# A change to a kernel

A Trainium2 kernel in Tile for eight cores. Each change is traced through the code before it is run; then its result is given, and at the end why.

## The inputs

From the reference program:

~~~python
kernel_name = 'mk_seq_postln_d1_jaxref_r4_ed1e14'
~~~

The reference program's inputs, by name, type and shape, before any split over the cores:

~~~text
L0_attn_x: bfloat16 [8, 512, 256]
L0_attn_Wqkv: bfloat16 [256, 768]
L0_attn_Wout: bfloat16 [256, 256]
L0_ffn_w1_w: bfloat16 [1024, 256]
L0_ffn_w1_s: bfloat16 [1024]
L0_ffn_w2_w: bfloat16 [1024, 256]
L0_ffn_w2_s: bfloat16 [1024]
L0_ffn_h1_w: bfloat16 [1024, 1024]
L0_ffn_h1_s: bfloat16 [1024]
L0_ffn_h2_w: bfloat16 [1024, 1024]
L0_ffn_h2_s: bfloat16 [1024]
L0_ffn_w3_w: bfloat16 [256, 1024]
L0_ffn_w3_s: bfloat16 [256]
~~~

## The kernel

This version passes the check below.

~~~python
import numpy as np
import ml_dtypes
from concourse import mybir, bass
from concourse.libnrt import PhysicalAddress, get_dma_mask_from_physical, logical_to_physical_core_id
BF = mybir.dt.bfloat16
F32 = mybir.dt.float32
ET = mybir.EngineType
AF = mybir.ActivationFunctionType
OP = mybir.AluOpType
def input_shard_spec():
    return {"L0_attn_x": (("core_a", "core_b", "hbm"), None, None)}
def _tables():
    r = np.arange(128) % 32
    d = r % 16
    theta = 1.0 / 10000.0 ** ((d % 8) / 8.0)
    ang = np.arange(512)[None, :] * theta[:, None]
    sign = np.where(d >= 8, -1.0, 1.0)[:, None]
    trig = np.where((r < 16)[:, None], np.cos(ang), sign * np.sin(ang))
    fold = np.zeros((128, 128))
    for g in range(4):
        for o in range(32):
            dd = o if o < 16 else (o - 16 + 8) % 16
            fold[32 * g + dd, 32 * g + o] = 1.0
            fold[32 * g + 16 + (dd + 8) % 16, 32 * g + o] = 1.0
    k, q = np.arange(128)[:, None], np.arange(128)[None, :]
    masks = np.concatenate([q >= k, q < k], axis=1).astype(np.float64)
    return np.concatenate([trig[:, 0:128], fold, np.eye(128), trig[:, 128:], masks], axis=1).astype(ml_dtypes.bfloat16)
def kernel(tc, ins, outs):
    nc = tc.nc
    out = outs[0]
    x = ins["L0_attn_x"]
    consts = nc.inline_tensor(_tables(), name="attn_tables")
    with (
        tc.sbuf_pool(name="w", bufs=1) as wp,
        tc.sbuf_pool(name="work", bufs=4) as sb,
        tc.psum_pool(name="ps_a", bufs=8) as ps_a,
    ):
        cst = wp.tile([128, 768], BF, name="cst")
        cmask = wp.tile([128, 256], BF, name="cmask")
        wq = wp.tile([128, 2, 256], BF, name="wq")
        wk = wp.tile([128, 2, 256], BF, name="wk")
        wv = wp.tile([128, 2, 256], BF, name="wv")
        wout = wp.tile([128, 2, 256], BF, name="wout")
        srow = wp.tile([32, 128], BF, name="srow")
        s3b = wp.tile([128, 256], BF, name="s3b")
        xT = [wp.tile([128, 2, 128], BF, name=f"xT{c}") for c in range(4)]
        w1T = wp.tile([128, 2, 1024], BF, name="w1T")
        w2T = wp.tile([128, 2, 1024], BF, name="w2T")
        h1T = [wp.tile([128, 8, 512], BF, name=f"h1T{i}") for i in range(2)]
        h2T = [wp.tile([128, 8, 512], BF, name=f"h2T{i}") for i in range(2)]
        w3T = wp.tile([128, 8, 256], BF, name="w3T")
        recv = wp.tile([128, 7, 4, 256], BF, name="recv")
        wq_v = ins["L0_attn_Wqkv"].rearrange("(k p) c -> p k c", p=128)
        nc.gpsimd.dma_start(out=wk[:], in_=wq_v[:, :, 256:512])
        nc.sync.dma_start_transpose(xT[0][:], x[0, 0:128])
        nc.scalar.dma_start(out=cst[:, 0:384], in_=consts[:, 0:384])
        nc.gpsimd.dma_start(out=wq[:], in_=wq_v[:, :, 0:256])
        nc.sync.dma_start_transpose(xT[1][:], x[0, 128:256])
        nc.scalar.dma_start(out=cst[:, 384:768], in_=consts[:, 384:768])
        nc.scalar.dma_start(out=wv[:], in_=wq_v[:, :, 512:768])
        nc.sync.dma_start_transpose(xT[2][:], x[0, 256:384])
        nc.sync.dma_start_transpose(xT[3][:], x[0, 384:512])
        nc.gpsimd.dma_start(out=cmask[:], in_=consts[:, 768:1024])
        nc.gpsimd.dma_start(out=wout[:], in_=ins["L0_attn_Wout"].rearrange("(k p) c -> p k c", p=128))
        for i, n in enumerate(("w1", "w2", "h1", "h2")):
            nc.gpsimd.dma_start(out=srow[8 * i : 8 * i + 8, :], in_=ins[f"L0_ffn_{n}_s"].rearrange("(o p) -> o p", p=128))
        nc.gpsimd.dma_start(out=s3b[:], in_=ins["L0_ffn_w3_s"].rearrange("(a c) -> a c", a=1).broadcast_to([128, 256]))
        nc.sync.dma_start_transpose(w1T[:], ins["L0_ffn_w1_w"][:])
        nc.sync.dma_start_transpose(w2T[:], ins["L0_ffn_w2_w"][:])
        for w, n in ((h1T, "h1"), (h2T, "h2")):
            for i in range(2):
                nc.sync.dma_start_transpose(w[i][:], ins[f"L0_ffn_{n}_w"][512 * i : 512 * i + 512, :])
        nc.sync.dma_start_transpose(w3T[:], ins["L0_ffn_w3_w"][:])
        fold, ident = cst[:, 128:256], cst[:, 256:384]
        trig = [cst[:, c : c + 128] for c in (0, 384, 512, 640)]
        zero = wp.tile([128, 512], BF, name="zero")
        nc.vector.memset(zero[:], 0.0)
        mhalf = wp.tile([128, 1], F32, name="mhalf")
        nc.vector.memset(mhalf[:], -0.5)
        eps = wp.tile([128, 1], F32, name="eps")
        nc.vector.memset(eps[:], 1e-5)
        ones = wp.tile([128, 1], BF, name="ones")
        nc.vector.memset(ones[:], 1.0)
        one = wp.tile([128, 1], F32, name="one")
        nc.vector.memset(one[:], 1.0)
        warm = wp.tile([128, 2], F32, name="warm")
        nc.scalar.activation(warm[:, 0:1], one[:], AF.Exp)
        nc.gpsimd.tensor_tensor(warm[:, 1:2], one[:], mhalf[:], OP.pow)
        def spin():
            p = ps_a.tile([128, 512], F32, name="pa")
            nc.tensor.matmul(p[:], zero[:, 0:128], zero[:], start=True, stop=True)
        def preload(i):
            nc.scalar.activation(warm[:, 0:1], one[:], (AF.Silu, AF.Gelu)[i])
        for i in range(6):
            spin()
        vone = [wp.tile([128, 16, 17], BF, name=f"vone{c}") for c in range(4)]
        for c in range(4):
            nc.vector.memset(vone[c][:, :, 16:17], 1.0)
        wdup = [[wp.tile([128, 16, 2, 16], BF, name=f"wdup{w}{k}") for k in range(2)] for w in range(2)]
        for which in (1, 0):
            for k in range(2):
                src = (wq, wk)[which][:, k].rearrange("p (h o d) -> p h o d", o=1, d=16).broadcast_to([128, 16, 2, 16])
                nc.vector.tensor_copy(wdup[which][k][:], src)
        qf, kf, kc, pend = {}, {}, {}, {}
        def halves(split):
            return (slice(0, 2), slice(2, 4)) if split else (slice(0, 4),)
        def project(which, c):
            ps = [ps_a.tile([128, 4, 128], F32, name="pa") for _ in halves(which and c == 0)]
            for t in range(4):
                p = ps[t * len(ps) // 4]
                for k in range(2):
                    nc.tensor.matmul(p[:, t], wdup[which][k][:, 4 * t : 4 * t + 4], xT[c][:, k], start=k == 0, stop=k == 1)
            pend["qk"[which], c] = ps
        def rotate(which, c):
            d = wp.tile([128, 4, 128], BF, name=f"{'qk'[which]}c{c}")
            ps = pend.pop(("qk"[which], c))
            for ts in halves(which and c == 0):
                p = ps[ts.start // 2] if len(ps) > 1 else ps[0]
                tr = trig[c].rearrange("p (o q) -> p o q", o=1).broadcast_to([128, ts.stop - ts.start, 128])
                nc.vector.tensor_tensor(d[:, ts], p[:, ts], tr, OP.mult)
            (qf, kc)[which][c] = d
        def fold_keys(c):
            ps = [ps_a.tile([128, 4, 128], F32, name="pa") for _ in halves(c == 0)]
            for p, ts in zip(ps, halves(c == 0)):
                nc.tensor.matmul(p[:, ts], fold, kc[c][:, ts], start=True, stop=True)
            pend["f", c] = ps
        def fold_copy(c, vec):
            d = wp.tile([128, 4, 128], BF, name=f"kf{c}")
            for p, ts in zip(pend.pop(("f", c)), halves(c == 0)):
                (nc.vector.tensor_copy if vec else nc.scalar.copy)(d[:, ts], p[:, ts])
            kf[c] = d
        def values(c):
            p = ps_a.tile([128, 16, 16], F32, name="pa")
            for k in range(2):
                nc.tensor.matmul(p[:], xT[c][:, k], wv[:, k], start=k == 0, stop=k == 1)
            pend["v", c] = p
        def values_copy(c):
            nc.vector.tensor_copy(vone[c][:, :, 0:16], pend.pop(("v", c))[:])
        x1 = [wp.tile([128, 256], BF, name=f"x1_{c}") for c in range(4)]
        x1T = [wp.tile([128, 2, 256], BF, name=f"x1T{c}") for c in range(2)]
        pts = {}
        def scores(qb, kb):
            s = [ps_a.tile([128, 4, 128], F32, name="pa") for j in range(4)]
            for t in range(4):
                for j in range(4):
                    r = slice(32 * j, 32 * j + 32)
                    nc.tensor.matmul(s[j][:, t], kf[kb][r, t], qf[qb][r, t], start=True, stop=True)
            pend["s", qb, kb] = s
        def exps(qb, kb, jp):
            s = pend["s", qb, kb]
            pt = sb.tile([128, 2, 4, 128], BF, name="pt", bufs=14)
            for jj in range(2):
                nc.scalar.activation(pt[:, jj], s[2 * jp + jj][:], AF.Exp, scale=0.25)
            pts[(qb, kb, jp)] = pt
        def mask(qb, kb, jp, vec):
            ptv = pts[(qb, kb, jp)][:].rearrange("p a b q -> p (a b) q")
            if vec:
                m = cmask[:, 0:128] if qb == kb else cmask[:, 128:256]
                mb = m.rearrange("p (o q) -> p o q", o=1).broadcast_to([128, 8, 128])
                nc.vector.tensor_tensor(ptv, ptv, mb, OP.mult)
            elif qb == kb:
                nc.gpsimd.affine_select(ptv, ptv, [[0, 8], [1, 128]], OP.is_ge, 0.0, base=0, channel_multiplier=-1)
            else:
                nc.gpsimd.affine_select(ptv, ptv, [[0, 8], [-1, 128]], OP.is_gt, 0.0, base=0, channel_multiplier=1)
        def stats(h, root):
            st = sb.tile([128, 6], F32, name="lnst")
            nc.vector.bn_stats(st[:], h)
            mv = sb.tile([128, 2], F32, name="lnmv")
            nc.vector.bn_aggr(mv[:], st[:])
            sd = sb.tile([128, 1], F32, name="lnsd")
            if not root:
                nc.vector.tensor_scalar(sd[:], mv[:, 1:2], 1e-5, None, OP.add)
            return h, mv, sd
        def invert(s, root):
            h, mv, sd = s
            rs = sb.tile([128, 1], F32, name="lnrs")
            if root:
                nc.scalar.activation(sd[:], mv[:, 1:2], AF.Sqrt, bias=eps[:])
                nc.vector.reciprocal(rs[:], sd[:])
            else:
                nc.gpsimd.tensor_tensor(rs[:], sd[:], mhalf[:], OP.pow)
            return h, mv, rs
        def standardize(s, dst):
            h, mv, rs = s
            nc.vector.tensor_scalar(dst, h, mv[:, 0:1], rs[:], OP.subtract, OP.mult)
        po, ots, lns = {}, {}, {}
        rden = wp.tile([128, 4, 16, 1], F32, name="rden")
        okay = wp.tile([128, 64], BF, name="okay")
        flag = wp.tile([1, 1], mybir.dt.int32, name="flag")
        def in_range():
            rf = rden[:].rearrange("p a h o -> p (a h o)")
            c = sb.tile([128, 64], F32, name="clamped")
            nc.vector.tensor_scalar(c[:], rf, 1e-30, 1e25, OP.max, OP.min)
            nc.vector.tensor_tensor(okay[:], c[:], rf, OP.is_equal)
        def count():
            p = ps_a.tile([1, 64], F32, name="pa")
            nc.tensor.matmul(p[:], ones[:], okay[:], start=True, stop=True)
            pend["n"] = p
        def total():
            f = sb.tile([1, 1], F32, name="count")
            nc.vector.tensor_reduce(f[:], pend.pop("n")[:], mybir.AxisListType.X, OP.add)
            nc.vector.tensor_copy(flag[:], f[:])
        def exact(qb):
            o = ps_a.tile([128, 16, 17], F32, name="pa")
            kbs = [kb for kb in (qb - 1, qb) if kb >= 0]
            n = len(kbs)
            for h in range(16):
                t, r = h // 4, slice(32 * (h % 4), 32 * (h % 4) + 32)
                s = ps_a.tile([128, n, 128], F32, name="pa")
                for i, kb in enumerate(kbs):
                    nc.tensor.matmul(s[:, i], qf[qb][r, t], kf[kb][r, t], start=True, stop=True)
                sm = sb.tile([128, n, 128], F32, name="sm", bufs=2)
                nc.scalar.copy(sm[:], s[:])
                for i, kb in enumerate(kbs):
                    if kb == qb:
                        nc.gpsimd.affine_select(sm[:, i], sm[:, i], [[-1, 128]], OP.is_ge, -3e38, base=0, channel_multiplier=1)
                    else:
                        nc.gpsimd.affine_select(sm[:, i], sm[:, i], [[1, 128]], OP.is_gt, -3e38, base=0, channel_multiplier=-1)
                m = sb.tile([128, 1], F32, name="rowmax", bufs=2)
                nc.vector.tensor_reduce(m[:], sm[:].rearrange("p a k -> p (a k)"), mybir.AxisListType.X, OP.max)
                nm = sb.tile([128, 1], F32, name="negmax", bufs=2)
                nc.vector.tensor_scalar(nm[:], m[:], -0.25, None, OP.mult)
                e = sb.tile([128, n, 128], BF, name="pn", bufs=2)
                nc.scalar.activation(e[:], sm[:], AF.Exp, bias=nm[:], scale=0.25)
                tp = ps_a.tile([128, n, 128], BF, name="pa")
                for i in range(n):
                    nc.tensor.transpose(tp[:, i], e[:, i], ident)
                pe_t = sb.tile([128, n, 128], BF, name="pnt", bufs=2)
                nc.vector.tensor_copy(pe_t[:], tp[:])
                for i, kb in enumerate(kbs):
                    nc.tensor.matmul(o[:, h], pe_t[:, i], vone[kb][:, h], start=i == 0, stop=i == n - 1)
            pend["o", qb] = o
        def weigh(qb):
            o = ps_a.tile([128, 16, 17], F32, name="pa")
            kbs = [kb for kb in (qb - 1, qb) if kb >= 0]
            for h in range(16):
                t, j = h // 4, h % 4
                for i, kb in enumerate(kbs):
                    nc.tensor.matmul(o[:, h], pts[(qb, kb, j // 2)][:, j % 2, t], vone[kb][:, h], start=i == 0, stop=i == len(kbs) - 1)
            pend["o", qb] = o
        def normalize(qb):
            o = pend.pop(("o", qb))
            rd = rden[:, qb]
            nc.vector.reciprocal(rd, o[:, :, 16:17])
            on = sb.tile([128, 16, 16], BF, name="on")
            nc.vector.tensor_tensor(on[:], o[:, :, 0:16], rd.broadcast_to([128, 16, 16]), OP.mult)
            po[qb] = on
        def flip(qb):
            ot_p = ps_a.tile([128, 2, 128], BF, name="pa")
            onf = po[qb][:].rearrange("p h d -> p (h d)")
            for k in range(2):
                nc.tensor.transpose(ot_p[:, k], onf[:, 128 * k : 128 * k + 128], ident)
            pend["t", qb] = ot_p
        def flip_copy(qb):
            ot = sb.tile([128, 2, 128], BF, name="ot")
            nc.vector.tensor_copy(ot[:], pend.pop(("t", qb))[:])
            ots[qb] = ot
        def outproj(qb):
            pr = ps_a.tile([128, 256], F32, name="pa")
            for i in range(2):
                nc.tensor.matmul(pr[:, 128 * i : 128 * i + 128], xT[qb][:, i], ident, start=True, stop=False)
                for k in range(2):
                    nc.tensor.matmul(pr[:, 128 * i : 128 * i + 128], ots[qb][:, k], wout[:, k, 128 * i : 128 * i + 128], start=False, stop=k == 1)
            pend["p", qb] = pr
        def stats1(qb):
            lns[qb] = stats(pend.pop(("p", qb))[:], False)
        def invert1(qb):
            lns[qb] = invert(lns[qb], False)
        def norm1(qb):
            standardize(lns.pop(qb), x1[qb][:])
        def flip_x1(qb):
            xp = ps_a.tile([128, 2, 128], BF, name="pa")
            for k in range(2):
                nc.tensor.transpose(xp[:, k], x1[qb][:, 128 * k : 128 * k + 128], ident)
            pend["x", qb] = xp
        def flip_x1_copy(qb):
            nc.vector.tensor_copy(x1T[qb // 2][:, :, 128 * (qb % 2) : 128 * (qb % 2) + 128], pend.pop(("x", qb))[:])
        g0 = wp.tile([128, 8, 512], BF, name="g0")
        g1 = wp.tile([128, 8, 512], BF, name="g1")
        g2 = wp.tile([128, 8, 512], BF, name="g2")
        w3s = wp.tile([128, 8, 256], BF, name="w3s")
        y = [wp.tile([128, 256], BF, name=f"y{i}") for i in range(4)]
        sc = wp.tile([128, 32], F32, name="sc")
        s1h = wp.tile([128, 8], F32, name="s1h")
        s12 = wp.tile([128, 8], F32, name="s12")
        def scales():
            pst = ps_a.tile([128, 32], BF, name="pa")
            nc.tensor.transpose(pst[:], srow[:], ident[0:32, 0:32])
            pend["c"] = pst
        def scales_copy():
            nc.vector.tensor_copy(sc[:], pend.pop("c")[:])
            nc.vector.tensor_scalar(s1h[:], sc[:, 0:8], 0.5, None, OP.mult)
            nc.vector.tensor_tensor(s12[:], s1h[:], sc[:, 8:16], OP.mult)
        def gated(hf, o):
            oc = slice(128 * o, 128 * o + 128)
            p = ps_a.tile([128, 2, 256], F32, name="pa")
            for i, w in enumerate((w1T, w2T)):
                for k in range(2):
                    nc.tensor.matmul(p[:, i], w[:, k, oc], x1T[hf][:, k], start=k == 0, stop=k == 1)
            pend["g", hf, o] = p
        def activate(hf, o):
            a = sb.tile([128, 256], F32, name="ga", bufs=8)
            fn, s = (AF.Tanh, s1h) if hf else (AF.Silu, sc)
            nc.scalar.activation(a[:], pend["g", hf, o][:, 0], fn, scale=s[:, o : o + 1])
            pend["a", hf, o] = a
        def product(hf, o):
            u = sb.tile([128, 256], F32, name="gu", bufs=8)
            nc.vector.scalar_tensor_tensor(u[:], pend["a", hf, o][:], 1.0, pend["g", hf, o][:, 0], OP.add, OP.mult)
            pend["a", hf, o] = u
        def gate(hf, o):
            a, s = pend.pop(("a", hf, o)), s12[:, o : o + 1] if hf else sc[:, 8 + o : 9 + o]
            nc.vector.scalar_tensor_tensor(g0[:, o, 256 * hf : 256 * hf + 256], pend.pop(("g", hf, o))[:, 1], s, a[:], OP.mult, OP.mult)
        def hidden(tk, o, w, src, p=None):
            oc = slice(128 * (o % 4), 128 * (o % 4) + 128)
            if p is None:
                p = ps_a.tile([128, tk.stop - tk.start], F32, name="pa")
            for k in range(8):
                nc.tensor.matmul(p[:], w[o // 4][:, k, oc], src[:, k, tk], start=k == 0, stop=k == 7)
            pend["h", tk.start, o] = p
        def gelu(tk, o, dst, sofs):
            nc.scalar.activation(dst[:, o, tk], pend.pop(("h", tk.start, o))[:], AF.Gelu, scale=sc[:, sofs + o : sofs + o + 1])
        def layer(tk, os, w, src, dst, sofs):
            for o in os:
                hidden(tk, o, w, src)
                gelu(tk, o, dst, sofs)
        lo, hi, both = slice(0, 256), slice(256, 512), slice(0, 512)
        def final(qb):
            hf, c = qb // 2, 128 * (qb % 2)
            p = ps_a.tile([128, 256], F32, name="pa")
            for i in range(2):
                nc.tensor.matmul(p[:, 128 * i : 128 * i + 128], x1T[hf][:, i, c : c + 128], ident, start=True, stop=False)
                for k in range(8):
                    nc.tensor.matmul(p[:, 128 * i : 128 * i + 128], g2[:, k, 128 * qb : 128 * qb + 128], w3s[:, k, 128 * i : 128 * i + 128], start=False, stop=k == 7)
            pend["y", qb] = p
        def stats2(qb, root):
            lns[qb] = stats(pend.pop(("y", qb))[:], root)
        def invert2(qb, root):
            lns[qb] = invert(lns[qb], root)
        def norm2(qb):
            standardize(lns.pop(qb), y[qb][:])
        steps = {
            "K": (lambda c: project(1, c), lambda c: []),
            "Q": (lambda c: project(0, c), lambda c: []),
            "k": (lambda c: rotate(1, c), lambda c: [f"K{c}"]),
            "q": (lambda c: rotate(0, c), lambda c: [f"Q{c}"]),
            "F": (fold_keys, lambda c: [f"k{c}"]),
            "f": (lambda c: fold_copy(c, c > 0), lambda c: [f"F{c}"]),
            "V": (values, lambda c: []),
            "v": (values_copy, lambda c: [f"V{c}"]),
            "S": (scores, lambda q, k: [f"f{k}", f"q{q}"]),
            "E": (exps, lambda q, k, j: [f"S{q}{k}"]),
            "D": (lambda q, k, j: mask(q, k, j, True), lambda q, k, j: [f"E{q}{k}{j}"]),
            "P": (lambda q, k, j: mask(q, k, j, False), lambda q, k, j: [f"E{q}{k}{j}"]),
            "W": (weigh, lambda q: [f"m{q}{k}{j}" for k in (q - 1, q) if k >= 0 for j in (0, 1)] + [f"v{k}" for k in (q - 1, q) if k >= 0]),
            "w": (normalize, lambda q: [f"W{q}"]),
            "T": (flip, lambda q: [f"w{q}"]),
            "t": (flip_copy, lambda q: [f"T{q}"]),
            "O": (outproj, lambda q: [f"t{q}"]),
            "o": (stats1, lambda q: [f"O{q}"]),
            "r": (invert1, lambda q: [f"o{q}"]),
            "A": (norm1, lambda q: [f"r{q}"]),
            "X": (flip_x1, lambda q: [f"A{q}"]),
            "x": (flip_x1_copy, lambda q: [f"X{q}"]),
            "B": (lambda _: in_range(), lambda _: [f"w{c}" for c in range(4)]),
            "N": (lambda _: count(), lambda _: ["B0"]),
            "n": (lambda _: total(), lambda _: ["N0"]),
            "Y": (preload, lambda i: []),
            "Z": (spin, lambda: []),
            "C": (lambda _: scales(), lambda _: []),
            "c": (lambda _: scales_copy(), lambda _: ["C0"]),
            "G": (gated, lambda h, o: [f"x{2 * h}", f"x{2 * h + 1}"]),
            "s": (activate, lambda h, o: [f"G{h}{o}", "c0"]),
            "u": (product, lambda h, o: [f"s{h}{o}"]),
            "h": (gate, lambda h, o: [f"u{h}{o}" if h else f"s{h}{o}"]),
            "H": (lambda h, o: hidden((lo, hi)[h], o, h1T, g0), lambda h, o: [f"h{h}{k}" for k in range(8)]),
            "L": (lambda h, o: gelu((lo, hi)[h], o, g1, 16), lambda h, o: [f"H{h}{o}"]),
        }
        pe = "K0 Q0 F0 K1 S00 Q1 F1 V0 K2 Q2 S11 V1 F2 S10 W0 K3 Q3 S22 T0 F3 V2 O0 S21 W1 C0 Z Z T1 V3 S33 X0 O1 Z S32 Z W2 Z Z X1 Z T2 G00 O2 G01 W3 G02 G03 X2 G04 T3 G05 G06 N0 G07 O3 Z H00 H01 H02 X3 H03 G10 G11 H04 G12 G13 H05 G14 G15 H06 G16 G17 H07"
        act = "f0 E000 E001 E110 E111 E100 E101 E220 E221 E210 E211 E330 E331 E320 E321 Y0 s00 s01 s02 s03 s04 s05 s06 s07 Y1 L00 L01 L02 L03 s10 s11 L04 s12 s13 L05 s14 s15 L06 s16 s17 L07"
        dve = "k0 q0 k1 q1 f1 v0 D000 k2 q2 v1 f2 w0 k3 q3 t0 f3 v2 o0 w1 A0 c0 t1 x0 D211 o1 v3 D331 A1 w2 x1 t2 o2 h00 h01 w3 A2 h02 x2 h03 t3 B0 h04 h05 h06 n0 h07 o3 A3 x3 u10 u11 h10 u12 h11 u13 h12 u14 h13 u15 h14 u16 h15 u17 h16 h17"
        pool = "P001 P110 P111 P100 P101 P220 r0 P221 P210 P330 r1 P320 P321 r2 r3"
        lists, done = [q.split() for q in (pe, act, dve, pool)], set()
        with tc.manual_schedule(engines={ET.PE, ET.Activation, ET.DVE, ET.Pool}):
            while any(lists):
                moved = False
                for q in lists:
                    while q:
                        fn, need = steps[q[0][0]]
                        a = [int(i) for i in q[0][1:]]
                        if not all(n in done for n in need(*a)):
                            break
                        fn(*a)
                        done.add("m" + q[0][1:] if q[0][0] in "DP" else q[0])
                        q.pop(0)
                        moved = True
                assert moved, lists
            nc.gpsimd.tensor_tensor(w3s[:], w3T[:], s3b[:].rearrange("p (o c) -> p o c", o=1).broadcast_to([128, 8, 256]), OP.mult)
            layer(hi, range(8), h1T, g0, g1, 16)
            layer(both, range(2), h2T, g1, g2, 24)
            for o in (2, 3):
                hidden(both, o, h2T, g1)
            open_o = {o: pend["h", 0, o] for o in (2, 3)}
            good = nc.values_load(flag[:], engines=[ET.PE, ET.Activation, ET.DVE, ET.Pool])
            with tc.If(good != 8192, preferred_fallthrough_block=True):
                for c in range(4):
                    exact(c)
                    for fn in (normalize, flip, flip_copy, outproj, stats1, invert1, norm1, flip_x1, flip_x1_copy):
                        fn(c)
                for hf in range(2):
                    for o in range(8):
                        gated(hf, o)
                        activate(hf, o)
                        if hf:
                            product(hf, o)
                        gate(hf, o)
                layer(both, range(8), h1T, g0, g1, 16)
                layer(both, range(2), h2T, g1, g2, 24)
                for o in (2, 3):
                    hidden(both, o, h2T, g1, open_o[o])
            for o in (2, 3):
                gelu(both, o, g2, 24)
            nc.gpsimd.tensor_copy(recv[:, 0, 0, 0:1], g2[:, 3, 0:1])
            layer(lo, range(4, 8), h2T, g1, g2, 24)
            for qb in (0, 1):
                final(qb)
                stats2(qb, False)
                invert2(qb, False)
                norm2(qb)
            layer(hi, range(4, 8), h2T, g1, g2, 24)
            nc.scalar.activation(warm[:, 0:1], one[:], AF.Sqrt)
            final(2)
            stats2(2, True)
            invert2(2, True)
            shift = sb.tile([128, 1], F32, name="shift")
            nc.vector.scalar_tensor_tensor(shift[:], lns[2][1][:, 0:1], -1.0, lns[2][2][:], OP.mult, OP.mult)
            final(3)
            stats2(3, True)
            h, mv, rs = lns.pop(2)
            nc.scalar.activation(y[2][:], h, AF.Identity, bias=shift[:], scale=rs[:])
            invert2(3, True)
            norm2(3)
        o_v = out[:, :, :].rearrange("b (t p) c -> b p t c", p=128)
        with tc.collective(replica_groups=[list(range(8))], shared_outs=[recv[:]], sems=4) as cc:
            for arm in tc.SwitchCoreId([ET.Pool, ET.SP]):
                rank = arm.logical % 8
                if rank == 0:
                    cc.wait_entry_barrier(synchronizes=[recv[:]])
                    total = 0
                    for r in range(1, 8):
                        ph = logical_to_physical_core_id(arm.logical + r, arm.node_id_4, trn_type="TRN2")
                        total += get_dma_mask_from_physical(ph, arm.pa.phys).bit_count()
                    for t in range(4):
                        nc.sync.dma_start(out=o_v[0][:, t], in_=y[t][:])
                        cc.wait_inc(cc.sems[t], total, acquire=[recv[:, :, t]])
                        nc.sync.dma_start(out=o_v[1:8, :, t].rearrange("b p c -> p b c"), in_=recv[:, :, t])
                else:
                    dst = logical_to_physical_core_id(arm.logical - rank, arm.node_id_4, trn_type="TRN2")
                    pa = PhysicalAddress.from_phys(dst)
                    mask_e = get_dma_mask_from_physical(arm.pa.phys, dst)
                    for t in range(4):
                        cc.remote_dma(
                            recv[:, rank - 1, t], y[t][:], remote_sem=cc.sems[t],
                            pid=pa.pnc, routing_id=pa.rid, dma_engine_mask=mask_e,
                        )
~~~

## The check

Each version is built for the chip and then run in the instruction-level simulator with its race detector on. The run must end, and the outputs must be finite and agree with the reference within bounds. A version can fail by a data race, a semaphore race, a deadlock, NaN or inf, wrong values, a read of memory that it has not written, or a refusal by the build. The simulator fills memory that was never written with NaN and refuses most reads of bytes that still belong to an earlier tile. Tile gives a tile its slot at its first write; tiles of one tag take their slots in the order in which the code first writes them, while other ready work may be reordered; a deadlock over slots is found when the kernel is built. The race detector takes semaphore waits and drains, with what follows from them, as order. Queue order serves between TensorE's matmuls and transposes, except in the row-tile case below; on another engine it does not order a compute instruction's write after an earlier compute instruction's read, whatever the distance. It also counts as data races, when nothing orders them, two engines on one PSUM bank and 32-partition quadrant, reads included; two matmuls from different row tiles of one tiling mode into one bank and quadrant; and two Pool instructions in which different Q7 cores both read or both write the same 16 partitions, the cores being counted from each operand's start partition. A wait on an engine's compute instruction covers its earlier compute instructions. Most reads of SBUF or PSUM bytes last written under another tensor's name are refused, padding included.

## Change 1, to the kernel above

~~~diff
--- before.py
+++ after.py
@@ -23,7 +23,7 @@
             fold[32 * g + dd, 32 * g + o] = 1.0
             fold[32 * g + 16 + (dd + 8) % 16, 32 * g + o] = 1.0
     k, q = np.arange(128)[:, None], np.arange(128)[None, :]
-    masks = np.concatenate([q >= k, q < k], axis=1).astype(np.float64)
+    masks = np.concatenate([q >= k, q < k, np.where(q < k, 0.0, -1e30), np.where(q >= k, 0.0, -1e30)], axis=1).astype(np.float64)
     return np.concatenate([trig[:, 0:128], fold, np.eye(128), trig[:, 128:], masks], axis=1).astype(ml_dtypes.bfloat16)
 def kernel(tc, ins, outs):
     nc = tc.nc
@@ -33,10 +33,11 @@
     with (
         tc.sbuf_pool(name="w", bufs=1) as wp,
         tc.sbuf_pool(name="work", bufs=4) as sb,
-        tc.psum_pool(name="ps_a", bufs=8) as ps_a,
+        tc.psum_pool(name="ps_s", bufs=6) as ps_s,
+        tc.psum_pool(name="ps_a", bufs=2) as ps_a,
     ):
         cst = wp.tile([128, 768], BF, name="cst")
-        cmask = wp.tile([128, 256], BF, name="cmask")
+        cmask = wp.tile([128, 512], BF, name="cmask")
         wq = wp.tile([128, 2, 256], BF, name="wq")
         wk = wp.tile([128, 2, 256], BF, name="wk")
         wv = wp.tile([128, 2, 256], BF, name="wv")
@@ -60,7 +61,7 @@
         nc.scalar.dma_start(out=wv[:], in_=wq_v[:, :, 512:768])
         nc.sync.dma_start_transpose(xT[2][:], x[0, 256:384])
         nc.sync.dma_start_transpose(xT[3][:], x[0, 384:512])
-        nc.gpsimd.dma_start(out=cmask[:], in_=consts[:, 768:1024])
+        nc.gpsimd.dma_start(out=cmask[:], in_=consts[:, 768:1280])
         nc.gpsimd.dma_start(out=wout[:], in_=ins["L0_attn_Wout"].rearrange("(k p) c -> p k c", p=128))
         for i, n in enumerate(("w1", "w2", "h1", "h2")):
             nc.gpsimd.dma_start(out=srow[8 * i : 8 * i + 8, :], in_=ins[f"L0_ffn_{n}_s"].rearrange("(o p) -> o p", p=128))
@@ -105,7 +106,7 @@
         def halves(split):
             return (slice(0, 2), slice(2, 4)) if split else (slice(0, 4),)
         def project(which, c):
-            ps = [ps_a.tile([128, 4, 128], F32, name="pa") for _ in halves(which and c == 0)]
+            ps = [ps_s.tile([128, 4, 128], F32, name="ps") if c == 0 else ps_a.tile([128, 4, 128], F32, name="pa") for _ in halves(which and c == 0)]
             for t in range(4):
                 p = ps[t * len(ps) // 4]
                 for k in range(2):
@@ -139,12 +140,19 @@
         x1 = [wp.tile([128, 256], BF, name=f"x1_{c}") for c in range(4)]
         x1T = [wp.tile([128, 2, 256], BF, name=f"x1T{c}") for c in range(2)]
         pts = {}
+        added = {(1, 0)}
         def scores(qb, kb):
-            s = [ps_a.tile([128, 4, 128], F32, name="pa") for j in range(4)]
+            s = [ps_s.tile([128, 4, 128], F32, name="ps") for j in range(4)]
+            add = (qb, kb) in added
+            if add:
+                neg = cmask[:, 256:384] if qb > kb else cmask[:, 384:512]
+                for j in range(4):
+                    nb = neg.rearrange("p (o q) -> p o q", o=1).broadcast_to([128, 4, 128])
+                    nc.tensor.matmul(s[j][:], ident, nb, start=True, stop=False)
             for t in range(4):
                 for j in range(4):
                     r = slice(32 * j, 32 * j + 32)
-                    nc.tensor.matmul(s[j][:, t], kf[kb][r, t], qf[qb][r, t], start=True, stop=True)
+                    nc.tensor.matmul(s[j][:, t], kf[kb][r, t], qf[qb][r, t], start=not add, stop=True)
             pend["s", qb, kb] = s
         def exps(qb, kb, jp):
             s = pend["s", qb, kb]
@@ -206,7 +214,7 @@
             n = len(kbs)
             for h in range(16):
                 t, r = h // 4, slice(32 * (h % 4), 32 * (h % 4) + 32)
-                s = ps_a.tile([128, n, 128], F32, name="pa")
+                s = ps_s.tile([128, n, 128], F32, name="ps")
                 for i, kb in enumerate(kbs):
                     nc.tensor.matmul(s[:, i], qf[qb][r, t], kf[kb][r, t], start=True, stop=True)
                 sm = sb.tile([128, n, 128], F32, name="sm", bufs=2)
@@ -222,7 +230,7 @@
                 nc.vector.tensor_scalar(nm[:], m[:], -0.25, None, OP.mult)
                 e = sb.tile([128, n, 128], BF, name="pn", bufs=2)
                 nc.scalar.activation(e[:], sm[:], AF.Exp, bias=nm[:], scale=0.25)
-                tp = ps_a.tile([128, n, 128], BF, name="pa")
+                tp = ps_s.tile([128, n, 128], BF, name="ps")
                 for i in range(n):
                     nc.tensor.transpose(tp[:, i], e[:, i], ident)
                 pe_t = sb.tile([128, n, 128], BF, name="pnt", bufs=2)
@@ -293,7 +301,7 @@
             nc.vector.tensor_tensor(s12[:], s1h[:], sc[:, 8:16], OP.mult)
         def gated(hf, o):
             oc = slice(128 * o, 128 * o + 128)
-            p = ps_a.tile([128, 2, 256], F32, name="pa")
+            p = ps_s.tile([128, 2, 256], F32, name="ps")
             for i, w in enumerate((w1T, w2T)):
                 for k in range(2):
                     nc.tensor.matmul(p[:, i], w[:, k, oc], x1T[hf][:, k], start=k == 0, stop=k == 1)
@@ -313,7 +321,7 @@
         def hidden(tk, o, w, src, p=None):
             oc = slice(128 * (o % 4), 128 * (o % 4) + 128)
             if p is None:
-                p = ps_a.tile([128, tk.stop - tk.start], F32, name="pa")
+                p = ps_s.tile([128, tk.stop - tk.start], F32, name="ps")
             for k in range(8):
                 nc.tensor.matmul(p[:], w[o // 4][:, k, oc], src[:, k, tk], start=k == 0, stop=k == 7)
             pend["h", tk.start, o] = p
@@ -351,7 +359,7 @@
             "E": (exps, lambda q, k, j: [f"S{q}{k}"]),
             "D": (lambda q, k, j: mask(q, k, j, True), lambda q, k, j: [f"E{q}{k}{j}"]),
             "P": (lambda q, k, j: mask(q, k, j, False), lambda q, k, j: [f"E{q}{k}{j}"]),
-            "W": (weigh, lambda q: [f"m{q}{k}{j}" for k in (q - 1, q) if k >= 0 for j in (0, 1)] + [f"v{k}" for k in (q - 1, q) if k >= 0]),
+            "W": (weigh, lambda q: [("E" if (q, k) in added else "m") + f"{q}{k}{j}" for k in (q - 1, q) if k >= 0 for j in (0, 1)] + [f"v{k}" for k in (q - 1, q) if k >= 0]),
             "w": (normalize, lambda q: [f"W{q}"]),
             "T": (flip, lambda q: [f"w{q}"]),
             "t": (flip_copy, lambda q: [f"T{q}"]),
@@ -375,10 +383,10 @@
             "H": (lambda h, o: hidden((lo, hi)[h], o, h1T, g0), lambda h, o: [f"h{h}{k}" for k in range(8)]),
             "L": (lambda h, o: gelu((lo, hi)[h], o, g1, 16), lambda h, o: [f"H{h}{o}"]),
         }
-        pe = "K0 Q0 F0 K1 S00 Q1 F1 V0 K2 Q2 S11 V1 F2 S10 W0 K3 Q3 S22 T0 F3 V2 O0 S21 W1 C0 Z Z T1 V3 S33 X0 O1 Z S32 Z W2 Z Z X1 Z T2 G00 O2 G01 W3 G02 G03 X2 G04 T3 G05 G06 N0 G07 O3 Z H00 H01 H02 X3 H03 G10 G11 H04 G12 G13 H05 G14 G15 H06 G16 G17 H07"
-        act = "f0 E000 E001 E110 E111 E100 E101 E220 E221 E210 E211 E330 E331 E320 E321 Y0 s00 s01 s02 s03 s04 s05 s06 s07 Y1 L00 L01 L02 L03 s10 s11 L04 s12 s13 L05 s14 s15 L06 s16 s17 L07"
-        dve = "k0 q0 k1 q1 f1 v0 D000 k2 q2 v1 f2 w0 k3 q3 t0 f3 v2 o0 w1 A0 c0 t1 x0 D211 o1 v3 D331 A1 w2 x1 t2 o2 h00 h01 w3 A2 h02 x2 h03 t3 B0 h04 h05 h06 n0 h07 o3 A3 x3 u10 u11 h10 u12 h11 u13 h12 u14 h13 u15 h14 u16 h15 u17 h16 h17"
-        pool = "P001 P110 P111 P100 P101 P220 r0 P221 P210 P330 r1 P320 P321 r2 r3"
+        pe = "K0 Q0 F0 K1 S00 Q1 F1 K2 S11 Q2 V0 S10 V1 F2 W0 K3 S22 Q3 T0 F3 V2 O0 S21 W1 V3 C0 X0 T1 S33 O1 S32 X1 G00 G01 W2 G02 G03 T2 G04 W3 O2 G05 T3 G06 X2 O3 G07 N0 X3 Z H00 H01 H02 G10 G11 H03 G12 G13 H04 G14 G15 H05 G16 G17 H06 H07"
+        act = "f0 E000 E001 E110 E111 E100 E101 E220 E221 E210 E211 E330 E331 E320 E321 Y0 s00 s01 s02 s03 s04 s05 s06 s07 Y1 L00 L01 L02 s10 s11 L03 s12 s13 L04 s14 s15 L05 s16 s17 L06 L07"
+        dve = "k0 q0 k1 q1 f1 k2 q2 v0 f2 v1 w0 k3 t0 q3 o0 f3 v2 w1 A0 t1 x0 v3 c0 o1 A1 x1 w2 t2 o2 h00 h01 w3 A2 h02 t3 x2 h03 o3 B0 h04 A3 h05 n0 x3 h06 h07 u10 u11 h10 u12 h11 u13 h12 u14 h13 u15 h14 u16 h15 u17 h16 h17"
+        pool = "P000 P001 P110 P111 P220 r0 P221 P210 r1 P211 P330 P331 P320 P321 r2 r3"
         lists, done = [q.split() for q in (pe, act, dve, pool)], set()
         with tc.manual_schedule(engines={ET.PE, ET.Activation, ET.DVE, ET.Pool}):
             while any(lists):
~~~

### Trace

1. The diff, hunk by hunk.
 - `_tables`: `masks` gains two 128-column blocks of 0 / -1e30.
 - Pools: `ps_a` drops from 8 buffers to 2, and `ps_s` with 6 appears; `cmask` grows to [128, 512].
 - The `cmask` DMA reads columns 768:1280.
 - `project`: the c == 0 tiles go to `ps_s` (tag `ps`), the rest stay on `pa`.
 - `scores`: four `ps` tiles; for (1,0) a matmul with `ident` writes the bank first, and the score matmuls use `start=not add`.
 - `exact`: `s` and `tp` go to `ps`.
 - `gated` and `hidden`: `ps`.
 - `W`: needs `E` in place of `m` for (1,0).
 - The four order strings change. P100 and P101 are gone; D000, D211 and D331 become P000, P211 and P331.

2. Table widths: 128 + 128 + 128 + 384 + 256 was 1024 columns; with two more blocks it is 1280. `consts[:, 768:1280]` is 512 columns, equal to `cmask`. bf16 holds -1e30 as a finite value. `cmask` grows by 512 bytes per partition, which is small. PSUM: 6 + 2 = 8 banks, the full count.

3. Is the added mask right? `out = ident.T @ nb` gives `out[k, q] = neg[k, q]`. For (1,0), `neg = cmask[:, 256:384]`, which is `np.where(q < k, 0.0, -1e30)`. The old mask for `qb != kb` kept q < k, so the sense is the same. The exponent is about 0.25 * -1e30, and exp of that is 0. `nb` is a step-0 view [128, 4, 128] of a bf16 SBUF tile, matching `s[j][:]`, 512 fp32 columns, one bank. `cmask` bytes 256:512 come from the DMA under that name. This closes.

4. Accumulation: the ident matmul with `start=True` covers the whole bank on all partitions, so every `has_written` bit there is set. The score matmuls with `start=False` then add, as the Trainium skill's PSUM page describes. Row tiles: the ident matmul uses K = 128, the scores K = 32 at rows 32j. Bank s[j] receives only row tile j among the 32-row ones, and the 128-row matmul is another tiling mode, so the check's clause on "different row tiles of one tiling mode" is not met. TensorE matmuls complete in program order by the same skill. This closes too.

5. `W` needs: W1 wants E100, E101, m110, m111, v0 and v1. m110 and m111 come from P110 and P111. W0 wants m000 and m001, from P000 and P001. W2 wants m210, m211, m220 and m221, from P210, P211, P220 and P221. W3 likewise has P320, P321, P330 and P331. Nothing is missing from the names.

6. Slots of tag `pa` are now two. Question: can each first write find a slot, given the engine orders? Tiles still on `pa`: F, K and Q for c > 0, V, W, T, O, X, C, N, Z. Walk in `pe` order. The six spins have no readers and free themselves.
 - F0 takes both slots; `f0` is first on ScalarE and needs only F0, so both come free.
 - K1 takes one, Q1 the other. F1 needs k1, which frees K1's slot. K2 takes Q1's after q1.
 - Q2 after f1; V0 after k2; V1 after q2; F2 after v0. The DVE order `k1 q1 f1 k2 q2 v0` serves these.

7. Middle of the walk. DVE continues `f2 v1 w0 k3 t0 q3 o0 f3 v2 w1`.
 - Holding V1 and F2: W0 takes a slot after f2. K3 takes V1's after v1.
 - Holding W0 and K3: Q3 takes W0's after w0.
 - Holding K3 and Q3: T0 takes K3's after k3.
 - Holding Q3 and T0: DVE runs t0, then q3; both need only tiles already written. F3 takes one slot, V2 the other.
 - Now the two slots hold F3 and V2. PE's next `pa` tile is O0 (`... T0 F3 V2 O0 S21 ...`).

8. What frees a slot for O0? F3's tile has one reader, `fold_copy(3, True)`, which is `nc.vector.tensor_copy`, list entry f3. V2's has one reader, `values_copy`, also `nc.vector.tensor_copy`, entry v2. On DVE the order is `q3 o0 f3 v2`: o0 stands before both. `stats1` runs `nc.vector.bn_stats` on `pend.pop(("p", qb))`, the tile that O0 writes. So O0 waits for f3 or v2, these wait behind o0 on DVE, and o0 waits for O0.

9. Could another tile leave a slot free? `outproj` is untouched and uses `ps_a.tile([128, 256], F32, name="pa")`; `values` and `fold_keys` are untouched as well; `ps_s` is a separate pool. Q3 and T0 were already counted as freed. First writes of the tag go in code order, and the PE list puts F3 and V2 before O0. Could DVE run f3 ahead of o0? The loop emits each list in order and pops only the head, and `tc.manual_schedule` names DVE and PE, so the printed order stands. In the code before, DVE had `f3 v2 o0` and eight slots, so neither half of the cycle was present.

10. The emission loop itself does not object: its `need` lists know data names only, not slots, so `assert moved` passes and the cycle is met in slot allocation.

11. Remaining places. `ps` with six slots: K0 takes two and Q0 one, and S00 needs four, so it waits for one of k0 and q0, both early on DVE. S11 needs slots freed by E000 and E001, which stand before E110 on ScalarE. G and H trail their `h`, `L` readers in matching order, not followed to the end. The masks moved to Pool use SBUF operands only.

12. Weighing: the mask arithmetic, widths and accumulation hold. The two-slot `pa` pool with `F3 V2 O0` on PE against `o0 f3 v2` on DVE is a closed cycle independent of timing, met while the kernel is built. The forecast is a deadlock over slots.

Verdict before the run: it deadlocks (chance of passing: 6 in 100).

### Result

The version deadlocked.

~~~text
concourse.bass_interp.DeadlockException: Deadlock detected!
Tile pa_468 (needed by I-469, InstMatmult from kernel.py::269) is waiting for a slot of tag 'pa' (without tag= or offset=, a tile's tag is its name) of pool 'ps_a' (bufs=2); all of that tag's slots are held by pa_459, pa_461.
If the tiles on a line above must be live at the same time, raise bufs= for their tag or give some of them another tag.
Core 0, ins I-470, InstMatmult from kernel.py::271 deadlocked waiting for instruction I-469, InstMatmult from kernel.py::269 to start in instruction I-470
Core 0, ins I-471, InstMatmult from kernel.py::271 deadlocked waiting for instruction I-470, InstMatmult from kernel.py::271 to start in instruction I-471
Core 0, ins I-472, InstMatmult from kernel.py::269 deadlocked waiting for instruction I-471, InstMatmult from kernel.py::271 to start in instruction I-472
Core 0, ins I-473, InstMatmult from kernel.py::271 deadlocked waiting for instruction I-472, InstMatmult from kernel.py::269 to start in instruction I-473
Core 0, ins I-473, InstMatmult from kernel.py::271 deadlocked waiting for instruction I-471, InstMatmult from kernel.py::271 to start in instruction I-473
Core 0, ins I-479, InstMatmult from kernel.py::155 deadlocked waiting for instruction I-474, InstMatmult from kernel.py::271 to start in instruction I-479
Core 0, ins I-480, InstMatmult from kernel.py::155 deadlocked waiting for instruction I-479, InstMatmult from kernel.py::155 to start in instruction I-480
Core 0, ins I-481, InstMatmult from kernel.py::155 deadlocked waiting for instruction I-480, InstMatmult from kernels/tile_own_6
~~~

## Trying a fix

Step 8 found it: I-469, line 269, is O0's first matmul; pa_468 is its tile, pa_459 and pa_461 are F3's and V2's. Unreported: V3 and C0 next fill both slots before X0, while `t1 x0` precede `v3 c0` and T1 follows X0. DVE must read each pair first.

~~~diff
--- before.py
+++ after.py
@@ -386,5 +386,5 @@
         pe = "K0 Q0 F0 K1 S00 Q1 F1 K2 S11 Q2 V0 S10 V1 F2 W0 K3 S22 Q3 T0 F3 V2 O0 S21 W1 V3 C0 X0 T1 S33 O1 S32 X1 G00 G01 W2 G02 G03 T2 G04 W3 O2 G05 T3 G06 X2 O3 G07 N0 X3 Z H00 H01 H02 G10 G11 H03 G12 G13 H04 G14 G15 H05 G16 G17 H06 H07"
         act = "f0 E000 E001 E110 E111 E100 E101 E220 E221 E210 E211 E330 E331 E320 E321 Y0 s00 s01 s02 s03 s04 s05 s06 s07 Y1 L00 L01 L02 s10 s11 L03 s12 s13 L04 s14 s15 L05 s16 s17 L06 L07"
-        dve = "k0 q0 k1 q1 f1 k2 q2 v0 f2 v1 w0 k3 t0 q3 o0 f3 v2 w1 A0 t1 x0 v3 c0 o1 A1 x1 w2 t2 o2 h00 h01 w3 A2 h02 t3 x2 h03 o3 B0 h04 A3 h05 n0 x3 h06 h07 u10 u11 h10 u12 h11 u13 h12 u14 h13 u15 h14 u16 h15 u17 h16 h17"
+        dve = "k0 q0 k1 q1 f1 k2 q2 v0 f2 v1 w0 k3 t0 q3 f3 v2 o0 w1 A0 v3 c0 t1 x0 o1 A1 x1 w2 t2 o2 h00 h01 w3 A2 h02 t3 x2 h03 o3 B0 h04 A3 h05 n0 x3 h06 h07 u10 u11 h10 u12 h11 u13 h12 u14 h13 u15 h14 u16 h15 u17 h16 h17"
         pool = "P000 P001 P110 P111 P220 r0 P221 P210 r1 P211 P330 P331 P320 P321 r2 r3"
         lists, done = [q.split() for q in (pe, act, dve, pool)], set()
~~~

O0 and W1 take the slots of F3 and V2. `w1` frees one for V3, and `A0`, the last reader of O0's tile, one for C0; `v3 c0` then admit X0 and T1. The remaining `pa` walk, with each O tile held until its A, closes, as does the six-slot `ps` walk. No tile or byte is added. The risk left is the first run of the added mask, whose accumulation mixes a 128-row matmul with 32-row ones. Chance of passing: 85 in 100.

The patched version stopped with an error in the simulator.

~~~text
concourse.bass_interp.WorkerFailure: Worker process crashed during simulation: 1 (exit code 1), 2 (exit code 1), 3 (exit code 1), 4 (exit code 1), 5 (exit code 1), 6 (exit code 1), 7 (exit code 1), 8 (exit code 1)
Worker 1 raised RuntimeError: I-352: start=False matmul into ps_340 outside an open accumulation group in that PSUM bank (none started, already stopped, or the data belongs to another group): missing start=True?
(The other workers' errors are in this exception's `raised`, and on stderr.)
~~~

### A second try, on top of the first

The slot deadlock is gone; a second fault that it hid now shows. By the numbering, ps_340 is likely s[0] of S10: four tiles take 340 to 343, four ident matmuls I-344 to I-347, the t = 0 scores I-348 to I-351. I-352 is then t = 1 into s[0]. The change opens one group per bank with `start=True, stop=False`, but every score has `stop=True`. The t = 0 score closes the group, and t = 1 comes with `start=False`. Each column block needs its own opening matmul just before its one closing score, as `outproj` does. Moving the stop to t = 3 would instead keep one group open per bank until then. Both other ident groups, in `outproj` and `final`, already pair start and stop per block.

~~~diff
--- before.py
+++ after.py
@@ -147,10 +147,9 @@
             if add:
                 neg = cmask[:, 256:384] if qb > kb else cmask[:, 384:512]
-                for j in range(4):
-                    nb = neg.rearrange("p (o q) -> p o q", o=1).broadcast_to([128, 4, 128])
-                    nc.tensor.matmul(s[j][:], ident, nb, start=True, stop=False)
             for t in range(4):
                 for j in range(4):
                     r = slice(32 * j, 32 * j + 32)
+                    if add:
+                        nc.tensor.matmul(s[j][:, t], ident, neg, start=True, stop=False)
                     nc.tensor.matmul(s[j][:, t], kf[kb][r, t], qf[qb][r, t], start=not add, stop=True)
             pend["s", qb, kb] = s
~~~

Every score in S10 now follows a start on the same 128 columns and closes that group before the bank's next one opens. A later start clears bits, not data, so finished blocks keep their sums. Twelve more matmuls are issued; tiles, slots and orders stay. The remaining risk is the alternation of 128-row and 32-row matmuls on one bank, which are different tiling modes, and anything that the stop in the simulator still hides. Chance of passing: 85 in 100.

The patched version passed the check.

The pass confirms that the first cycle is gone and that the bank accepts one closed group per block. No run isolated `v3 c0` or tried a stop at t = 3, and the patched version was not run on a chip. The first patch cures the slot deadlock. The second only satisfies the simulator's group rule: each opening matmul of the unpatched S10 sets every bit of its bank, and the stop does not clear them, so on trn2 the later scores would have added as well. Given up are `o0` ahead of `f3 v2`, `t1 x0` ahead of `v3 c0`, and S10's one whole-bank mask matmul per bank. "Each column block needs its own opening matmul" was not shown, since one open group per bank was not tried. "DVE must read each pair first" is too strong: f3 alone before o0 frees O0's slot.

## Why change 1 failed

A first write waits until a slot of its tag is released, and nothing later in that engine's order can pass it; so the releasing reader must not stand behind a reader of the waiting tile, or behind anything else that waits for that first write. Before the change, `bufs=8` and DVE's `f3 v2 o0` protected these lines.

Here the simulator refuses a `start=False` matmul once a stop has closed its bank's group. Before, each score matmul was a group of its own. By the Trainium skill's page on PSUM, the last-matmul flag has no effect on trn2.

On a chip. The build stops while the instructions are being ordered, so no program exists and nothing reaches a chip.

The trace in hindsight. The forecast was right, by the right cause. Steps 7 and 8 decided it. The walk stopped at O0, so it did not reach `C0 X0 T1` on PE against `t1 x0 v3 c0` on DVE.

False words:
- Step 4, "This closes too", and step 12, "accumulation hold": they hold by the skill's account of the bits, but not for the check. The first score in each bank has `stop=True`, and the first try's run refused the next one.
- Step 6's list "Tiles still on `pa`" leaves out `final`'s `p` and the `o` of `exact`.
- Step 3, "`cmask` bytes 256:512": these are columns; in bf16 they are bytes 512:1024 of each partition.
- Step 11, "S11 needs slots freed by E000 and E001": after k0 and q0, two of six are free and E000 frees two more, which makes four.

Step 4's tiling-mode remark fits the last run: the patched version alternates 128-row and 32-row matmuls in one bank and passed. Step 11 left G and H unfollowed; the patched version keeps their order with six slots and passed.

To carry over. When a PSUM tag's `bufs` is cut and engine order strings are rewritten together, walk all of the tag's first writes in order, past the first cycle found, and check that the reader releasing each needed slot does not stand behind, on its own engine, a reader of the tile still waiting for that slot, or anything else that waits for that write, directly or through another engine. When a matmul is put in front of others to accumulate, check the stop of each one as well as its start.
